# A change to a kernel

A Trainium2 kernel in raw Bass. Each change is traced through the code before it is run; then its result is given, and at the end why.

## The inputs

From the reference program:

~~~python
kernel_name = 'mk_seq_preln_d1_jaxref_r8_678c91'
~~~

The reference program's inputs, by name, type and shape:

~~~text
L0_attn_x: float32 [4, 512, 128]
L0_attn_wq: float32 [128, 128]
L0_attn_w_down: float32 [128, 64]
L0_attn_wk_up: float32 [64, 128]
L0_attn_wv_up: float32 [64, 128]
L0_attn_wo: float32 [128, 128]
L0_ffn_gate_w: float32 [8, 128]
L0_ffn_expert_bias: float32 [8]
L0_ffn_w1: float32 [8, 128, 352]
L0_ffn_w2: float32 [8, 352, 128]
L0_ffn_w3: float32 [8, 128, 352]
~~~

## The kernel

This version passes the check below. Parts that the changes do not touch are left out, as marked.

~~~python
from contextlib import ExitStack
import numpy as np
import concourse.bass as bass
from concourse import mybir
F32 = mybir.dt.float32
BF16 = mybir.dt.bfloat16
U32 = mybir.dt.uint32
I32 = mybir.dt.int32
ALU = mybir.AluOpType
ACT = mybir.ActivationFunctionType
AXX = mybir.AxisListType.X
P = 128
NB, T, E = 4, 512, 128
H = 16
# ... lines 15 to 18 left out
QT = T // P
NT = NB * QT
EPS = 1e-5
SCALE = 1.0 / float(np.sqrt(D))
# ... lines 23 to 25 left out
SHIFT_ROW = STEP * MASKS
ROWS = SHIFT_ROW + PARTS
BIG = 2.0 ** 126
HG = 4
NHG = H // HG
NU = NB * NHG
RING = 3
VR = 16
AUG = 32
NE, HID = 8, 352
# ... lines 36 to 44 stand in the diff
NM = len(UNITS)
def by_dimension(w):
    v = np.asarray(w).reshape(w.shape[0], H, D // 2, 2)
    own = v.transpose(0, 2, 3, 1).reshape(w.shape[0], E)
    swapped = v[..., ::-1].transpose(0, 2, 3, 1).reshape(w.shape[0], E)
    return np.stack([own, swapped], 1)
# ... lines 51 to 58 left out
def constants():
# ... lines 60 to 73 left out
    return {
        "c_rope": rope.reshape(P, 2 * T),
        "c_krows": np.tile(k_rows, (1, H)).astype(bf),
        "c_ones": np.ones((PARTS, H * T), np.float32).astype(bf),
        "c_qrows": np.tile(q_rows, (1, H)).astype(bf),
        "c_eye": np.eye(P, dtype=np.float32),
        "c_eye16": np.eye(P).astype(bf),
# ... lines 81 to 88 stand in the diff
    }
def build_block(nc, x, expert_bias, w1, w2, w3, out, l_wq, l_wkv, l_wo, l_gate,
                c_rope, c_krows, c_ones, c_qrows, c_eye, c_eye16, c_count, c_expert, c_table, c_dest, c_pad):
    ds = bass.ds
    with ExitStack() as ctx:
        def sb(name, shape, dt=F32):
            return ctx.enter_context(nc.sbuf_tensor(name, shape, dt))
        def ps(name, shape, dt=F32):
            return ctx.enter_context(nc.psum_tensor(name, shape, dt))
        def sem(name):
            return ctx.enter_context(nc.semaphore(name))
        q_dram = nc.dram_tensor("q_dram", (NB, PARTS, P, T), BF16, kind="Internal").ap()
        k_dram = nc.dram_tensor("k_dram", (NB, PARTS, P, T), BF16, kind="Internal").ap()
        rows_dram = nc.dram_tensor("rows_dram", ((NE + 1) * REGION, ROW), F32, kind="Internal").ap()
# ... lines 103 to 109 left out
        work = sb("work", [P, 8 * T])
# ... lines 111 to 114 left out
        attn = sb("attn", [P, QT, E])
# ... lines 116 to 121 left out
        eye = sb("eye", [P, P])
# ... lines 123 to 133 left out
        shiftT = sb("shiftT", [SR, 2, P], BF16)
        inverse_sums = sb("inverse_sums", [P, QT, HG, 1])
        gwT = sb("gwT", [P, NE])
# ... lines 137 to 146 stand in the diff
        place = sb("place", [P, 2, QT], U32)
# ... lines 148 to 155 stand in the diff
        w13 = [place_of(w, 1)[:, 0:NE * HID].rearrange("p (e n) -> p e n", e=NE) for w in range(2)]
        w2_sb = place_of(0, 2)[:, 0:NE * 3 * E].rearrange("p (e j n) -> p e j n", e=NE, j=3)
        y_sb = place_of(0, 0).rearrange("p (k t e) -> p k t e", k=2, e=E)
        assert max(NE * HID, NE * 3 * E, 2 * NT * E) <= SEQ
        block_area, cut = place_of(1, 2), [0]
        def of_block_area(*dims):
            a = cut[0]
            cut[0] += int(np.prod(dims))
            assert cut[0] <= SEQ
# ... lines 165 to 173 stand in the diff
        ps_b = ps("ps_b", [P, 4, T])
        ps_o = ps("ps_o", [P, T])
        ps_m = ps("ps_m", [P, T])
        ps_b2 = ps_b[:, :, :].rearrange("p (s w) t -> p s w t", s=2)
        shiftT_ps = ps_m[0:SR, 0:P // 2].bitcast(BF16)
        heads_ps = ps_m[:, :].rearrange("p (q a r) -> p q a r", q=QT, a=HG)
        x_loaded = [sem(f"x_loaded{b}") for b in range(NB)]
        wkv_loaded, wq_loaded, eye_loaded = sem("wkv_loaded"), sem("wq_loaded"), sem("eye_loaded")
        eye16_loaded = sem("eye16_loaded")
        rope_loaded, r_loaded = sem("rope_loaded"), sem("r_loaded")
        rows_loaded = [sem(f"rows_loaded{r}") for r in range(RING)]
        stats_done, moments_done, var_done = sem("stats_done"), sem("moments_done"), sem("var_done")
        half_set, rstd_done, xn_ready = sem("half_set"), sem("rstd_done"), sem("xn_ready")
        w_ready = sem("w_ready")
        xT_ps, xT_copied = sem("xT_ps"), sem("xT_copied")
        proj_done, rope_read = sem("proj_done"), sem("rope_read")
        q_step = sem("q_step")
        sum_done, part0_done, rest_done = sem("sum_done"), sem("part0_done"), sem("rest_done")
        part1_done, part2_done = sem("part1_done"), sem("part2_done")
        parts_saved = [[sem(f"q_saved{b}"), sem(f"k_saved{b}")] for b in range(NB)]
        group0_loaded = sem("group0_loaded")
        stack_loaded = [sem(f"stack_loaded{b}") for b in range(NB)]
        max_scores, max_read = sem("max_scores"), sem("max_read")
        shift_step = sem("shift_step")
        shift_loaded = [sem("shift_loaded0"), sem("shift_loaded1")]
        aug_filled = sem("aug_filled")
        scores_ready, exp_done, pv_done = sem("scores_ready"), sem("exp_done"), sem("pv_done")
        heads_copied, inv_done = sem("heads_copied"), sem("inv_done")
        bank_filled, bank_read = sem("bank_filled"), sem("bank_read")
        experts_loaded, pad_saved = sem("experts_loaded"), sem("pad_saved")
        stats2, moments2, var2, rstd2 = sem("stats2"), sem("moments2"), sem("var2"), sem("rstd2")
        xn2_ready, route_step, gate_exp = sem("xn2_ready"), sem("route_step"), sem("gate_exp")
# ... lines 206 to 216 stand in the diff
        block = ctx.enter_context(nc.Block())
        x_tiles = x.rearrange("b (t p) e -> p (b t) e", p=P)
        out_tiles = out.rearrange("b (t p) e -> p (b t) e", p=P)
# ... lines 220 to 227 left out
        def _(sp):
            sp.dma_start(x_sb[:, tiles(0), :], x_tiles[:, tiles(0), :]).then_inc(x_loaded[0], 16)
            sp.dma_start(wkv, l_wkv).then_inc(wkv_loaded, 16)
            sp.dma_start(x_sb[:, tiles(1), :], x_tiles[:, tiles(1), :]).then_inc(x_loaded[1], 16)
            def mask_rows(r):
                sp.dma_start(q_stack[PARTS:SHIFT_ROW:STEP, r, :], c_qrows).then_inc(rows_loaded[r], 16)
                sp.dma_start(k_stack[PARTS:SHIFT_ROW:STEP, r, :], c_krows).then_inc(rows_loaded[r], 16)
# ... lines 235 to 270 left out
            for u in range(NU):
                load_shift(u)
                for c in range(2, 6):
                    b, w = chain_batch(c), c % 2
                    if u == SAVE_AFTER[c]:
                        for part in range(PARTS):
                            sp.wait_ge((part0_done, part1_done, part2_done)[part], c + 1)
                            save_part(b, w, part)
                    if u == LOAD_AFTER[c]:
                        if b >= RING:
                            sp.wait_ge(pv_done, QT * NHG * (b - RING + 1))
                        sp.wait_ge(parts_saved[b][w], 16 * PARTS)
                        load_stack(b, w, every, stack_loaded[b])
                if u == 0:
                    sp.dma_start(x_sb[:, tiles(3), :], x_tiles[:, tiles(3), :]).then_inc(x_loaded[3], 16)
                if u == 1:
                    mask_rows(2)
                    sp.dma_start(rows_dram[NE * REGION:NE * REGION + P, :], c_pad).then_inc(pad_saved, 16)
                if u == 2:
                    for dst, src in ((wo_sb[:], l_wo), (gwT[:], l_gate),
# ... lines 291 to 313 stand in the diff
                    sp.dma_start(y_sb[:, k, tiles(b), :], y_tok[k, :, tiles(b), :]).then_inc(y_loaded[b], 16)
            for b in range(NB):
                sp.wait_ge(out_ready, b + 1)
                sp.dma_start(out_tiles[:, tiles(b), :], x_sb[:, tiles(b), :]).then_inc(out_saved, 16)
            sp.wait_ge(out_saved, 16 * NB)
        @block.gpsimd
        def _(pool):
# ... lines 321 to 357 left out
            def second_deviation(b):
                pool.wait_ge(var2, b + 1)
                nc.gpsimd.tensor_tensor(rstd[:, 0:QT], veps[:, 0:QT], half[:], ALU.pow).then_inc(rstd2, 1)
            def second_norm(b):
                pool.wait_ge(rstd2, b + 1)
                if b:
                    pool.wait_ge(bank_filled, filled("turn", b - 1))
                    pool.wait_ge(rows_ready, 2 * QT * b)
                for j in range(QT):
                    nc.gpsimd.tensor_scalar(xn2[:, j], x_sb[:, b * QT + j, :], moments[:, j, 0:1], rstd[:, j:j + 1],
                                            ALU.subtract, ALU.mult).then_inc(xn2_ready, 1)
            def send_rows(b):
                pool.wait_ge(place_ready, b + 1)
                for j in range(QT):
                    for k in range(2):
                        pool.wait_ge(rows_ready, (b * QT + j) * 2 + k + 1)
                        nc.gpsimd.indirect_dma_start(
                            out=rows_dram, out_offset=bass.IndirectOffsetOnAxis(ap=place[:, k, j:j + 1], axis=0),
                            in_=rows[:, k, j, :], in_offset=None).then_inc(rows_sent, 16)
# ... lines 377 to 383 left out
            normalise(2)
            split(2)
            split(3)
# ... lines 387 to 398 stand in the diff
                nc.gpsimd.indirect_dma_start(
# ... lines 400 to 405 stand in the diff
            act.dma_start(w_proj[:, 0:2, :].rearrange("p i e -> p (i e)"), l_wq).then_inc(wq_loaded, 16)
            act.dma_start(rope[:].rearrange("p k t -> p (k t)"), c_rope).then_inc(rope_loaded, 16)
            act.dma_start(eye16[:], c_eye16).then_inc(eye16_loaded, 16)
            def copy_xT(b, bank):
# ... lines 410 to 415 left out
                nc.scalar.copy(xT[:, b % 2, :], bank).then_inc(xT_copied if b < 2 else bank_read, 1)
            def round_part0(c):
# ... lines 418 to 421 left out
                nc.scalar.copy(chain_parts(c)[:, 0], split_area[:, 2]).then_inc(part0_done, 1)
# ... lines 423 to 431 left out
            def exponential(p):
# ... lines 433 to 437 left out
                nc.scalar.activation(prob[:, v % 2, 2 * j:2 * j + 2, 0:n], ps_b2[:, j, :, 0:n], ACT.Exp,
                                     scale=SCALE).then_inc(exp_done, 1)
# ... lines 440 to 450 left out
            def scale_rows(b):
                act.wait_ge(xn2_ready, QT * (b + 1))
                act.wait_ge(route_step, STEPS_PER_ROUTE * b + STEPS_TO_SCORES)
                if b:
                    act.wait_ge(rows_sent, 16 * 2 * QT * b)
                for j in range(QT):
                    for k in range(2):
                        nc.scalar.activation(rows[:, k, j, 0:E], xn2[:, j], ACT.Copy,
                                             scale=picked[:, 0, k, j:j + 1]).then_inc(rows_ready, 1)
            def load_experts(b):
                act.wait_ge(pv_done, QT * NHG * (b + 1))
                if b == 1:
                    for w, src in enumerate((w1, w3)):
                        act.dma_start(w13[w], src.rearrange("e k n -> k e n")).then_inc(experts_loaded, 16)
                else:
                    for j, (j0, nj) in enumerate(HJ):
                        act.dma_start(w2_sb[0:nj, :, j, :], w2[:, j0:j0 + nj, :].rearrange("e k n -> k e n")).then_inc(experts_loaded, 16)
            copy_xT(0, ps_o[:])
            round_part0(0)
            copy_v(0)
            round_part1(0)
            copy_xT(1, ps_o[:])
# ... lines 473 to 479 stand in the diff
                    round_part0(n)
                elif what == "round1":
                    round_part1(n)
                elif what == "v":
                    copy_v(n)
                elif what == "scores":
# ... lines 486 to 488 left out
                elif what == "attn":
                    copy_bank("attn", n, attnT)
                elif what == "turn":
                    copy_bank("turn", n, xn2T)
                elif what == "gate exp":
                    exp_gate(n)
                elif what == "scale":
# ... lines 496 to 528 stand in the diff
                dve.wait_ge(x_loaded[b], 16)
                if b:
                    dve.wait_ge(moments_done, QT * b)
# ... lines 532 to 538 left out
                nc.vector.tensor_scalar(veps[:, tiles(b)], moments[:, tiles(b), 1], EPS, None, ALU.add).then_inc(var_done, 1)
# ... lines 540 to 579 left out
            def split_maxima(u):
                own, done = negmax[:, u % 2], 4 * u
# ... lines 582 to 611 left out
            logits = per(ps_m[:, 0:QT * NE])
# ... lines 613 to 631 left out
            def second_norm(b):
                dve.wait_ge(rstd2, b + 1)
                dve.wait_ge(bank_filled, filled("turn", b - 1))
                dve.wait_ge(rows_ready, 2 * QT * b)
                for j in range(QT):
                    nc.vector.tensor_scalar(xn2[:, j], x_sb[:, b * QT + j, :], moments[:, j, 0:1], rstd[:, j:j + 1],
                                            ALU.subtract, ALU.mult).then_inc(xn2_ready, 1)
# ... lines 639 to 644 left out
            def choose(b):
# ... lines 646 to 667 left out
            def find_places(b):
# ... lines 669 to 678 left out
                dve.wait_ge(bank_read, filled("ranks", b))
            norm_stats(0)
            norm(0)
            dve.wait_ge(bank_filled, filled("wkv", 0))
            nc.vector.tensor_copy(w_proj[:, 2:5, :].rearrange("p i e -> p (i e)"), ps_m[:, 0:3 * E]).then_inc(bank_read, 1)
            norm_stats(1)
            dve.wait_ge(rope_loaded, 16)
            for b in range(2):
# ... lines 687 to 689 left out
                for i in (2, 3):
                    rotate(b, i, split_area[:, i % 2])
# ... lines 692 to 698 stand in the diff
                    split_maxima(n)
                elif what == "shift":
                    copy_shiftT(n)
                elif what == "stats":
                    norm_stats(n)
                elif what == "project":
# ... lines 705 to 707 left out
                elif what == "out":
                    add_residual(n)
                elif what == "norm2" and n == NB - 1:
                    second_norm(n)
                elif what == "logits":
                    gate_input(n)
                elif what == "choose":
# ... lines 715 to 778 stand in the diff
                dve.wait_ge(y_added, b + 1)
                nc.vector.tensor_tensor(x_sb[:, tiles(b), :], x_sb[:, tiles(b), :], y_sb[:, 1, tiles(b), :], ALU.add).then_inc(out_ready, 1)
        @block.tensor
        def _(pe):
# ... lines 783 to 785 left out
            def turn_x(b):
# ... lines 787 to 794 left out
                for j in range(QT):
                    last = nc.tensor.transpose(bank[:, j * P:(j + 1) * P], xn[:, j, :], eye[:])
# ... lines 797 to 810 left out
            def project_v(b):
                take_bank("v", b)
                for j in range(QT):
                    last = nc.tensor.matmul(ps_m[:, j * P:(j + 1) * P], xT[:, b % 2, j * P:(j + 1) * P], w_proj[:, 4], start=True, stop=True)
# ... lines 815 to 819 left out
            def max_unit(m):
# ... lines 821 to 835 left out
                for a in range(nh):
                    h = HG * hg + a0 + a
                    last = nc.tensor.matmul(ps_a[:, m % 2, a * keys:(a + 1) * keys], qs(b, h, qt * P, P, SHIFT_ROW),
# ... lines 839 to 846 left out
            def scores(p):
# ... lines 848 to 856 left out
                for a in range(2):
                    h = HG * hg + 2 * j + a
                    last = nc.tensor.matmul(ps_b2[:, j, a, 0:T - kt * P], ks(b, h, kt * P, P, ROWS),
                                            qs(b, h, kt * P, T - kt * P, ROWS), start=True, stop=True)
                last.then_inc(scores_ready, 1)
            def values(v):
# ... lines 863 to 871 left out
                for a in range(HG):
                    c = (kt * H + HG * hg + a) * VR
                    last = nc.tensor.matmul(ps_o[a * AUG:(a + 1) * AUG, kt * P:T], v_aug[:, b % 2, c:c + AUG],
                                            prob[:, v % 2, a, 0:T - kt * P], start=kt == 0, stop=kt == QT - 1)
                last.then_inc(pv_done, 1)
            def turn_heads(u):
                pe.wait_ge(heads_copied, u + 1)
                take_bank("heads", u)
                for j in range(QT):
                    last = nc.tensor.transpose(ps_m[:, j * P:(j + 1) * P], heads_sb[:, u % 2, j * P:(j + 1) * P], eye[:])
                last.then_inc(bank_filled, 1)
            def turn_attn(b):
                take_bank("attn", b)
                for j in range(QT):
                    last = nc.tensor.transpose(ps_m[:, j * P:(j + 1) * P], attn[:, j, :], eye[:])
                last.then_inc(bank_filled, 1)
            def out_project(b):
# ... lines 889 to 891 left out
                for j in range(QT):
                    last = nc.tensor.matmul(ps_m[:, j * P:(j + 1) * P], attnT[:, j * P:(j + 1) * P], wo_sb[:], start=True, stop=True)
                last.then_inc(bank_filled, 1)
            def turn_xn2(b):
                pe.wait_ge(xn2_ready, QT * (b + 1))
                take_bank("turn", b)
                for j in range(QT):
                    last = nc.tensor.transpose(ps_m[:, j * P:(j + 1) * P], xn2[:, j, :], eye[:])
                last.then_inc(bank_filled, 1)
            def gate_logits(b):
                take_bank("logits", b)
                for j in range(QT):
                    last = nc.tensor.matmul(ps_m[:, j * NE:(j + 1) * NE], xn2T[:, j * P:(j + 1) * P], gwT[:], start=True, stop=True)
                last.then_inc(bank_filled, 1)
            def ranks(b):
# ... lines 907 to 913 left out
                for j in range(QT):
                    last = nc.tensor.matmul(ps_m[:, QT * NE:QT * NE + NE], count[:, 1], taken[:, j * NE:(j + 1) * NE],
                                            start=(j == 0), stop=(j == QT - 1))
                last.then_inc(bank_filled, 1)
            pe.wait_ge(wkv_loaded, 16)
            nc.tensor.matmul(ps_m[:, 0:3 * E], wkv[:, 0:E], wkv[:, E:4 * E], start=True, stop=True).then_inc(bank_filled, 1)
            pe.wait_ge(eye_loaded, 16)
            for b in range(2):
                turn_x(b)
# ... lines 923 to 929 stand in the diff
                    transpose_shift(n)
                elif what == "scores":
                    scores(n)
                elif what == "values":
                    values(n)
                elif what == "heads":
# ... lines 936 to 942 left out
                elif what == "attn":
                    turn_attn(n)
                elif what == "out":
                    out_project(n)
                elif what == "turn":
                    turn_xn2(n)
                elif what == "logits":
# ... lines 950 to 1001 stand in the diff
LOAD_AFTER = {2: 4, 3: 5, 4: 8, 5: 9}
def stages():
    at = [(4 * (u + 1), "shift", u) for u in range(NU)] + [(4 * (u + 3) + 2, "heads", u) for u in range(NU - 1)]
    at += [(2, "stats", 2), (12, "stats", 3)]
    for b, x, first, rounds, v in ((2, 5, (6, 7, 9, 10), (9, 11, 13, 15), 25), (3, 19, (20, 21, 23, 24), (23, 25, 27, 29), 41)):
        at += [(x, "x", b), (v, "v", b)] + [(g, "project", 4 * b + i) for i, g in enumerate(first)]
        c = 2 + 2 * (b - 2)
        at += [(rounds[0], "round0", c), (rounds[1], "round1", c), (rounds[2], "round0", c + 1), (rounds[3], "round1", c + 1)]
    chain = ("attn", "out", "norm2", "turn", "logits", "gate exp", "choose", "scale", "ranks")
    for b, when in ((0, (27, 29, 31, 33, 35, 36, 37, 38, 39)), (1, (43, 45, 47, 49, 50, 51, 52, 53, 54)),
# ... lines 1012 to 1021 stand in the diff
        left = MAX_PER_STEP[kt] if s < NU else 0
        v = g - 2 * QT
        def maximum(more):
            nonlocal m
            if more:
                order.append(("max", m))
                m += 1
        maximum(left)
        order += [(what, n) for when, what, n in at if when == g]
        for j in range(2):
            if v >= 0:
                order.append(("scores", 2 * v + j))
            maximum(left > 1 + j)
        if v >= 1:
            order.append(("values", v - 1))
            if v % QT == 0:
                order.append(("gather", v // QT - 1))
        maximum(left > 3)
# ... lines 1040 to 1050 stand in the diff
STACK_DMAS = 16 * (PARTS + PARTS * PARTS)
STEPS_PER_ROUTE, STEPS_TO_SCORES = 18, 12
_PLAIN = ["L0_attn_x", "L0_ffn_expert_bias", "L0_ffn_w1", "L0_ffn_w2", "L0_ffn_w3"]
_LAID_OUT = ["L0_attn_wq", "L0_attn_w_down", "L0_attn_wk_up", "L0_attn_wv_up", "L0_attn_wo", "L0_ffn_gate_w"]
def kernel(**inputs):
# ... lines 1056 to 1059 left out
    for name in _PLAIN:
        a = np.ascontiguousarray(inputs[name])
        arrays[name] = a
        args.append(nc.dram_tensor(name, a.shape, mybir.dt.from_np(a.dtype), kind="ExternalInput").ap())
# ... lines 1064 to 1072 left out
~~~

## The check

Each version is built for the chip and then run in the instruction-level simulator with its race detector on. The run must end, and the outputs must be finite and agree with the reference within bounds. A version can fail by a data race, a semaphore race, a deadlock, NaN or inf, wrong values, a read of memory that it has not written, or a refusal by the build. The simulator fills memory that was never written with NaN and refuses most reads of bytes that still belong to an earlier tile.

## Change 1, to the kernel above

~~~diff
--- before.py
+++ after.py
@@ -36,9 +36,10 @@
 HJ = [(0, 128), (128, 128), (256, 96)]
 HP = 3 * P
 REGION = NB * T + P
-NBLK = -(-(2 * NB * T + NE * (P - 1)) // P)
-NBLK += -NBLK % 4
-NQ = NBLK // 4
+EARLY = (2 * (NB - 1) * T - NE * (P - 1)) // P // 4 * 4
+NBLK = (2 * NB * T + NE * (P - 1)) // P
+LATE = NBLK - EARLY
+LATE_ROOM = LATE + -LATE % 4
 ROW = E + 1
 NOWHERE = 1 << 20
 UNITS = ([(3, a, 1) for a in range(HG)] + [(2, a, 1) for a in range(HG)] + [(1, a, 2) for a in range(0, HG, 2)] + [(0, 0, HG)])
@@ -81,8 +82,8 @@
         "c_count": np.stack([np.triu(np.ones((P, P)), 1), np.ones((P, P))], 1).astype(bf),
         "c_expert": np.tile(np.stack([np.arange(NE), REGION * np.arange(NE)]).astype(np.float32), (P, 1, 1)),
         "c_table": np.concatenate([
-            np.repeat(np.arange(NBLK), NE), np.tril(np.ones((NE, NE))).ravel(), REGION * np.arange(NE),
-            np.arange(NBLK), np.tile(8.0 ** np.arange(4), NQ)]).astype(np.float32)[None],
+            np.repeat(np.arange(LATE_ROOM), NE), np.tril(np.ones((NE, NE))).ravel(), REGION * np.arange(NE + 1),
+            P * np.arange(LATE_ROOM), np.tile(8.0 ** np.arange(4), LATE_ROOM // 4)]).astype(np.float32)[None],
         "c_dest": (np.arange(2)[None, None] * NB * T + np.arange(NT)[None, :, None] * P
                    + np.arange(P)[:, None, None]).astype(np.int32),
         "c_pad": pad,
@@ -137,10 +138,15 @@
         bias_sb = sb("bias_sb", [P, NE])
         expert = sb("expert", [P, 2, NE])
         dest = sb("dest", [P, NT, 2], I32)
-        table_in = sb("table_in", [1, NBLK * NE + NE * NE + NE + 2 * NBLK])
+        table_in = sb("table_in", [1, LATE_ROOM * NE + NE * NE + NE + 1 + 2 * LATE_ROOM])
         free_row = sb("free_row", [1, NE], I32)
-        first_rows = sb("first_rows", [1, NBLK], I32)
-        experts = sb("experts", [1, NQ], I32)
+        first_rows = sb("first_rows", [1, EARLY + LATE_ROOM], I32)
+        experts = sb("experts", [1, (EARLY + LATE_ROOM) // 4], I32)
+        early = sb("early", [1, NE + 1])
+        begin = sb("begin", [1, NE + 1])
+        step = sb("step", [1, NE])
+        wide = sb("wide", [1, 2, LATE_ROOM, NE])
+        narrow = sb("narrow", [1, 8, LATE_ROOM])
         route = sb("route", [P, 12, QT * NE])
         taken = sb("taken", [P, QT * NE], BF16)
         picked = sb("picked", [P, 4, 2, QT])
@@ -148,8 +154,6 @@
         prob = work[:, :].rearrange("p (s g t) -> p s g t", s=2, g=HG)
         q_area = work[:, 0:4 * T].rearrange("p (k t) -> p k t", k=4)
         wkv = work[0:L, 4 * T:4 * T + 4 * E]
-        tables = work[0:1, 0:2 * NBLK * NE].rearrange("p (k n) -> p k n", k=2)
-        short = work[0:1, 2 * NBLK * NE:(2 * NE + 8) * NBLK].rearrange("p (k n) -> p k n", k=8)
         SEQ = H * T // 2
         area = stack[:, :, :, :].rearrange("p w r n -> p (w r n)").bitcast(F32)
         place_of = lambda w, r: area[:, (w * RING + r) * SEQ:(w * RING + r + 1) * SEQ]
@@ -165,9 +169,8 @@
             return block_area[:, a:cut[0]].rearrange("p (s n) -> p s n", s=dims[0])
         blk = of_block_area(4, ROW)
         blkT = of_block_area(2, P)
-        gate = of_block_area(2, HID)
-        hid = of_block_area(2, HID)
-        hidT = of_block_area(2, HP)
+        gate = of_block_area(2, HP)
+        hid = of_block_area(2, HP)
         y_rows = of_block_area(4, E)
         where = of_block_area(4, 1).bitcast(U32)
         ps_a = ps("ps_a", [P, 2, T])
@@ -206,11 +209,12 @@
         taken_ready, rows_ready, place_ready = sem("taken_ready"), sem("rows_ready"), sem("place_ready")
         best_found = sem("best_found")
         rows_sent = sem("rows_sent")
+        early_step, early_ready = sem("early_step"), sem("early_ready")
         table_step, table_ready = sem("table_step"), sem("table_ready")
         blk_loaded = [sem(f"blk_loaded{k}") for k in range(4)]
         where_done, blkT_ps, blkT_copied = sem("where_done"), sem("blkT_ps"), sem("blkT_copied")
         up_done, gate_done, hid_done = sem("up_done"), sem("gate_done"), sem("hid_done")
-        hidT_ps, hidT_copied, down_done, y_ready = sem("hidT_ps"), sem("hidT_copied"), sem("down_done"), sem("y_ready")
+        down_done, y_ready = sem("down_done"), sem("y_ready")
         y_sent = [sem(f"y_sent{k}") for k in range(4)]
         y_loaded = [sem(f"y_loaded{b}") for b in range(NB)]
         y_added, out_ready, out_saved = sem("y_added"), sem("out_ready"), sem("out_saved")
@@ -291,23 +295,34 @@
                                      (bias_sb[:], expert_bias.unsqueeze(0).to_broadcast([P, NE])),
                                      (count[:], c_count), (expert[:], c_expert), (table_in[:], c_table), (dest[:], c_dest)):
                         sp.dma_start(dst, src).then_inc(r_loaded, 16)
-            sp.wait_ge(table_ready, 1)
-            for e in range(0, NE, 2):
-                row = sp.value_load(free_row[0:1, e:e + 1], min_val=e * REGION, max_val=(e + 1) * REGION - P)
-                sp.dma_start(rows_dram[ds(row, P), :], c_pad).then_inc(pad_saved, 16)
+            def pad_even():
+                sp.wait_ge(table_ready, 1)
+                for e in range(0, NE, 2):
+                    row = sp.value_load(free_row[0:1, e:e + 1], min_val=e * REGION, max_val=(e + 1) * REGION - P)
+                    sp.dma_start(rows_dram[ds(row, P), :], c_pad).then_inc(pad_saved, 16)
             def load_block(n):
-                row = sp.value_load(first_rows[0:1, n:n + 1], min_val=0, max_val=NE * REGION)
-                sp.dma_start(blk[:, n % 4, :], rows_dram[ds(row, P), :]).then_inc(blk_loaded[n % 4], 16)
-            sp.wait_ge(table_ready, 2)
-            sp.wait_ge(rows_sent, 16 * 2 * NT)
-            sp.wait_ge(pad_saved, 16 * (NE + 1))
-            for n in range(NBLK):
+                if n == 0:
+                    sp.wait_ge(early_ready, 1)
+                    sp.wait_ge(rows_sent, 16 * 2 * QT * (NB - 1))
+                if n == EARLY:
+                    sp.wait_ge(table_ready, 2)
+                    sp.wait_ge(rows_sent, 16 * 2 * NT)
+                    sp.wait_ge(pad_saved, 16 * (NE + 1))
                 if n >= 4:
                     sp.wait_ge(blkT_ps, n - 3)
                     sp.wait_ge(where_done, n - 3)
-                load_block(n)
+                row = sp.value_load(first_rows[0:1, n:n + 1], min_val=0, max_val=NE * REGION)
+                sp.dma_start(blk[:, n % 4, :], rows_dram[ds(row, P), :]).then_inc(blk_loaded[n % 4], 16)
+            for what, n in LAST_STEPS:
+                if what == "early table":
+                    for k in range(4):
+                        load_block(k)
+                elif what == "turn blk" and n + 4 < NBLK:
+                    load_block(n + 4)
+                elif what == "pads":
+                    pad_even()
             for k in range(4):
-                sp.wait_ge(y_sent[k], 16 * (NBLK // 4))
+                sp.wait_ge(y_sent[k], 16 * len(range(k, NBLK, 4)))
             y_tok = y_dram.rearrange("(k t p) e -> k p t e", k=2, p=P)
             for b in range(NB):
                 for k in range(2):
@@ -387,12 +402,11 @@
             normalise(3)
             split(4)
             split(5)
-            for b in range(NB):
+            for b in range(NB - 1):
                 second_deviation(b)
-                if b < NB - 1:
-                    second_norm(b)
+                second_norm(b)
                 send_rows(b)
-            for n in range(NBLK):
+            def send_result(n):
                 k = n % 4
                 pool.wait_ge(where_done, n + 1)
                 pool.wait_ge(y_ready, n + 1)
@@ -400,6 +414,13 @@
                     out=y_dram, out_offset=bass.IndirectOffsetOnAxis(ap=where[:, k, :], axis=0),
                     in_=y_rows[:, k, :], in_offset=None, bounds_check=2 * NB * T - 1,
                     oob_is_err=False).then_inc(y_sent[k], 16)
+            for what, n in LAST_STEPS:
+                if what == "out":
+                    second_deviation(n)
+                elif what == "ranks":
+                    send_rows(n)
+                elif what == "down":
+                    send_result(n)
         @block.scalar
         def _(act):
             act.dma_start(eye[:], c_eye).then_inc(eye_loaded, 16)
@@ -473,7 +494,22 @@
             round_part0(1)
             copy_v(1)
             round_part1(1)
-            for what, n in STEPS:
+            def pad_odd():
+                act.wait_ge(table_ready, 1)
+                for e in range(1, NE, 2):
+                    row = act.value_load(free_row[0:1, e:e + 1], min_val=e * REGION, max_val=(e + 1) * REGION - P)
+                    act.dma_start(rows_dram[ds(row, P), :], c_pad).then_inc(pad_saved, 16)
+            def copy_blkT(n):
+                act.wait_ge(blkT_ps, n + 1)
+                if n >= 2:
+                    act.wait_ge(up_done, n - 1)
+                nc.scalar.copy(blkT[:, n % 2, :], ps_o[:, 0:P]).then_inc(blkT_copied, 1)
+            def silu(n):
+                act.wait_ge(up_done, n + 1)
+                if n >= 2:
+                    act.wait_ge(hid_done, n - 1)
+                nc.scalar.activation(gate[:, n % 2, :], ps_b[:, 2 * (n % 2), 0:HP], ACT.Silu).then_inc(gate_done, 1)
+            for what, n in STEPS + LAST_STEPS:
                 if what == "x":
                     copy_xT(n, ps_m[:])
                 elif what == "round0":
@@ -496,33 +532,12 @@
                     scale_rows(n)
                 elif what == "experts":
                     load_experts(n)
-            act.wait_ge(table_ready, 1)
-            for e in range(1, NE, 2):
-                row = act.value_load(free_row[0:1, e:e + 1], min_val=e * REGION, max_val=(e + 1) * REGION - P)
-                act.dma_start(rows_dram[ds(row, P), :], c_pad).then_inc(pad_saved, 16)
-            def copy_blkT(n):
-                act.wait_ge(blkT_ps, n + 1)
-                if n >= 2:
-                    act.wait_ge(up_done, n - 1)
-                nc.scalar.copy(blkT[:, n % 2, :], ps_o[:, 0:P]).then_inc(blkT_copied, 1)
-            def silu(n):
-                act.wait_ge(up_done, n + 1)
-                if n >= 2:
-                    act.wait_ge(hid_done, n - 1)
-                nc.scalar.activation(gate[:, n % 2, :], ps_b[:, 2 * (n % 2), 0:HID], ACT.Silu).then_inc(gate_done, 1)
-            def copy_hidT(n):
-                act.wait_ge(hidT_ps, n + 1)
-                if n >= 2:
-                    act.wait_ge(down_done, n - 1)
-                nc.scalar.copy(hidT[:, n % 2, :], ps_a[:, n % 2, 0:HP]).then_inc(hidT_copied, 1)
-            copy_blkT(0)
-            for n in range(NBLK):
-                if n + 1 < NBLK:
-                    copy_blkT(n + 1)
-                silu(n)
-                if n:
-                    copy_hidT(n - 1)
-            copy_hidT(NBLK - 1)
+                elif what == "pads":
+                    pad_odd()
+                elif what == "turn blk":
+                    copy_blkT(n)
+                elif what == "up":
+                    silu(n)
         @block.vector
         def _(dve):
             def norm_stats(b):
@@ -692,7 +707,85 @@
                 for i in (0, 1):
                     rotate(b, i, q_area[:, i % 2])
                 split_queries(b)
-            for what, n in STEPS:
+            n0 = LATE_ROOM * NE
+            block_no = table_in[:, 0:n0].rearrange("p (n e) -> p n e", e=NE)
+            up_to = table_in[:, n0:n0 + NE * NE].rearrange("p (e f) -> p e f", e=NE)
+            n1 = n0 + NE * NE + NE + 1
+            region = table_in[:, n0 + NE * NE:n1]
+            block_row = table_in[:, n1:n1 + LATE_ROOM]
+            place_value = table_in[:, n1 + LATE_ROOM:n1 + 2 * LATE_ROOM]
+            S = [narrow[:, k] for k in range(8)]
+            e1 = lambda k: S[k][:, 0:NE]
+            n_early, n_table = [0], [0]
+            def early_tabled(instruction):
+                n_early[0] += 1
+                instruction.then_inc(early_step, 1)
+                dve.wait_ge(early_step, n_early[0])
+            def tabled(instruction):
+                n_table[0] += 1
+                instruction.then_inc(table_step, 1)
+                dve.wait_ge(table_step, n_table[0])
+            def early_table():
+                nb = EARLY
+                early_tabled(nc.vector.memset(early[:], 0.0))
+                early_tabled(nc.vector.tensor_tensor(e1(0).bitcast(I32), expert[0:1, 1], region[:, 0:NE], ALU.subtract))
+                early_tabled(nc.vector.tensor_scalar(e1(1).bitcast(I32), e1(0).bitcast(I32), P.bit_length() - 1, None, ALU.logical_shift_right))
+                early_tabled(nc.vector.tensor_copy(e1(2), e1(1).bitcast(I32)))
+                early_tabled(nc.vector.tensor_tensor(wide[:, 0, 0:NE], up_to, e1(2).unsqueeze(1).to_broadcast([1, NE, NE]), ALU.mult))
+                early_tabled(nc.vector.tensor_reduce(e1(3), wide[:, 0, 0:NE], AXX, ALU.add))
+                early_tabled(nc.vector.tensor_scalar(e1(4), e1(3), float(EARLY), None, ALU.min))
+                early_tabled(nc.vector.tensor_copy(early[:, 0:1], e1(4)[:, 0:1]))
+                early_tabled(nc.vector.tensor_tensor(early[:, 1:NE], e1(4)[:, 1:NE], e1(4)[:, 0:NE - 1], ALU.subtract))
+                early_tabled(nc.vector.tensor_scalar(e1(5), early[:, 0:NE], -float(P), float(REGION), ALU.mult, ALU.add))
+                early_tabled(nc.vector.tensor_tensor(wide[:, 0, 0:nb], block_no[:, 0:nb], e1(4).unsqueeze(1).to_broadcast([1, nb, NE]), ALU.is_ge))
+                early_tabled(nc.vector.tensor_tensor(wide[:, 1, 0:nb], wide[:, 0, 0:nb], e1(5).unsqueeze(1).to_broadcast([1, nb, NE]), ALU.mult))
+                early_tabled(nc.vector.tensor_reduce(S[6][:, 0:nb], wide[:, 1, 0:nb], AXX, ALU.add))
+                nc.vector.tensor_tensor(first_rows[:, 0:nb], S[6][:, 0:nb], block_row[:, 0:nb], ALU.add).then_inc(early_ready, 1)
+                early_tabled(nc.vector.tensor_reduce(S[7][:, 0:nb], wide[:, 0, 0:nb], AXX, ALU.add))
+                early_tabled(nc.vector.tensor_tensor(S[0][:, 0:nb], S[7][:, 0:nb], place_value[:, 0:nb], ALU.mult))
+                early_tabled(nc.vector.tensor_reduce(S[1][:, 0:nb // 4], S[0][:, 0:nb].rearrange("p (g n) -> p g n", n=4), AXX, ALU.add))
+                nc.vector.tensor_copy(experts[:, 0:nb // 4], S[1][:, 0:nb // 4]).then_inc(early_ready, 1)
+                early_tabled(nc.vector.tensor_scalar(begin[:], early[:], float(P), None, ALU.mult))
+                early_tabled(nc.vector.tensor_tensor(begin[:], begin[:], region, ALU.add))
+                early_tabled(nc.vector.tensor_tensor(step[:], begin[:, 1:NE + 1], begin[:, 0:NE], ALU.subtract))
+            def late_table():
+                nc.vector.tensor_copy(free_row[:], expert[0:1, 1]).then_inc(table_ready, 1)
+                tabled(nc.vector.tensor_tensor(e1(0), expert[0:1, 1], region[:, 0:NE], ALU.subtract))
+                tabled(nc.vector.tensor_scalar(e1(1).bitcast(I32), e1(0), float(P - 1), None, ALU.add))
+                tabled(nc.vector.tensor_scalar(e1(2).bitcast(I32), e1(1).bitcast(I32), P.bit_length() - 1, None, ALU.logical_shift_right))
+                tabled(nc.vector.tensor_copy(e1(3), e1(2).bitcast(I32)))
+                tabled(nc.vector.tensor_tensor(e1(4), e1(3), early[:, 0:NE], ALU.subtract))
+                tabled(nc.vector.tensor_tensor(wide[:, 0, 0:NE], up_to, e1(4).unsqueeze(1).to_broadcast([1, NE, NE]), ALU.mult))
+                tabled(nc.vector.tensor_reduce(e1(5), wide[:, 0, 0:NE], AXX, ALU.add))
+                tabled(nc.vector.tensor_scalar(e1(6), e1(4), -float(P), None, ALU.mult))
+                tabled(nc.vector.tensor_tensor(e1(7), e1(6), step[:], ALU.add))
+                tabled(nc.vector.tensor_tensor(wide[:, 0], block_no, e1(5).unsqueeze(1).to_broadcast([1, LATE_ROOM, NE]), ALU.is_ge))
+                tabled(nc.vector.tensor_tensor(wide[:, 1], wide[:, 0], e1(7).unsqueeze(1).to_broadcast([1, LATE_ROOM, NE]), ALU.mult))
+                tabled(nc.vector.tensor_reduce(S[0], wide[:, 1], AXX, ALU.add))
+                tabled(nc.vector.tensor_tensor(S[1], S[0], block_row, ALU.add))
+                nc.vector.tensor_scalar(first_rows[:, EARLY:], S[1], begin[:, 0:1], float(NE * REGION),
+                                        ALU.add, ALU.min).then_inc(table_ready, 1)
+                tabled(nc.vector.tensor_reduce(S[2], wide[:, 0], AXX, ALU.add))
+                tabled(nc.vector.tensor_scalar(S[3], S[2], float(NE - 1), None, ALU.min))
+                tabled(nc.vector.tensor_tensor(S[4], S[3], place_value, ALU.mult))
+                tabled(nc.vector.tensor_reduce(S[5][:, 0:LATE_ROOM // 4], S[4].rearrange("p (g n) -> p g n", n=4), AXX, ALU.add))
+                nc.vector.tensor_copy(experts[:, EARLY // 4:], S[5][:, 0:LATE_ROOM // 4]).then_inc(table_ready, 1)
+            def keep_where(n):
+                k = n % 4
+                dve.wait_ge(blk_loaded[k], n // 4 * 16 + 16)
+                if n >= 4:
+                    dve.wait_ge(y_sent[k], n // 4 * 16)
+                nc.vector.tensor_copy(where[:, k, :], blk[:, k, E:E + 1].bitcast(U32)).then_inc(where_done, 1)
+            def product(n):
+                dve.wait_ge(gate_done, n + 1)
+                if n >= 2:
+                    dve.wait_ge(down_done, n - 1)
+                nc.vector.tensor_tensor(hid[:, n % 2, :], ps_b[:, 2 * (n % 2) + 1, 0:HP], gate[:, n % 2, :],
+                                        ALU.mult).then_inc(hid_done, 1)
+            def result(n):
+                dve.wait_ge(down_done, n + 1)
+                nc.vector.tensor_copy(y_rows[:, n % 4, :], ps_a[:, n % 2, 0:E]).then_inc(y_ready, 1)
+            for what, n in STEPS + LAST_STEPS:
                 if what == "max":
                     maximum(n)
                 elif what == "split":
@@ -715,64 +808,15 @@
                     choose(n)
                 elif what == "ranks":
                     find_places(n)
-            n_table = [0]
-            def tabled(instruction):
-                n_table[0] += 1
-                instruction.then_inc(table_step, 1)
-                dve.wait_ge(table_step, n_table[0])
-            n0 = NBLK * NE
-            block_no = table_in[:, 0:n0].rearrange("p (n e) -> p n e", e=NE)
-            up_to = table_in[:, n0:n0 + NE * NE].rearrange("p (e f) -> p e f", e=NE)
-            first_row = table_in[:, n0 + NE * NE:n0 + NE * NE + NE]
-            n1 = n0 + NE * NE + NE
-            block_no1 = table_in[:, n1:n1 + NBLK]
-            place_value = table_in[:, n1 + NBLK:n1 + 2 * NBLK]
-            wide = [tables[:, k].rearrange("p (n e) -> p n e", e=NE) for k in range(2)]
-            S = [short[:, k] for k in range(8)]
-            e1 = lambda k: S[k][:, 0:NE]
-            nc.vector.tensor_copy(free_row[:], expert[0:1, 1]).then_inc(table_ready, 1)
-            tabled(nc.vector.tensor_tensor(e1(0), expert[0:1, 1], first_row, ALU.subtract))
-            tabled(nc.vector.tensor_scalar(e1(1).bitcast(I32), e1(0), float(P - 1), None, ALU.add))
-            tabled(nc.vector.tensor_scalar(e1(2).bitcast(I32), e1(1).bitcast(I32), P.bit_length() - 1, None, ALU.logical_shift_right))
-            tabled(nc.vector.tensor_copy(e1(3), e1(2).bitcast(I32)))
-            in_blocks = e1(3)
-            tabled(nc.vector.tensor_tensor(wide[0][:, 0:NE], up_to, in_blocks.unsqueeze(1).to_broadcast([1, NE, NE]), ALU.mult))
-            tabled(nc.vector.tensor_reduce(e1(4), wide[0][:, 0:NE], AXX, ALU.add))
-            tabled(nc.vector.tensor_tensor(wide[0], block_no, e1(4).unsqueeze(1).to_broadcast([1, NBLK, NE]), ALU.is_ge))
-            tabled(nc.vector.tensor_reduce(S[5], wide[0], AXX, ALU.add))
-            tabled(nc.vector.tensor_tensor(wide[1], wide[0], in_blocks.unsqueeze(1).to_broadcast([1, NBLK, NE]), ALU.mult))
-            tabled(nc.vector.tensor_reduce(S[6], wide[1], AXX, ALU.add))
-            tabled(nc.vector.tensor_tensor(S[7], block_no1, S[6], ALU.subtract))
-            tabled(nc.vector.tensor_scalar(S[0], S[5], float(NE), float(P), ALU.is_lt, ALU.mult))
-            tabled(nc.vector.tensor_tensor(S[1], S[7], S[0], ALU.mult))
-            tabled(nc.vector.tensor_scalar(S[2], S[5], float(REGION), None, ALU.mult))
-            nc.vector.tensor_tensor(first_rows[:], S[1], S[2], ALU.add).then_inc(table_ready, 1)
-            tabled(nc.vector.tensor_scalar(S[3], S[5], float(NE - 1), None, ALU.min))
-            tabled(nc.vector.tensor_tensor(S[4], S[3], place_value, ALU.mult))
-            tabled(nc.vector.tensor_reduce(S[6][:, 0:NQ], S[4].rearrange("p (g n) -> p g n", n=4), AXX, ALU.add))
-            nc.vector.tensor_copy(experts[:], S[6][:, 0:NQ]).then_inc(table_ready, 1)
-            def keep_where(n):
-                k = n % 4
-                dve.wait_ge(blk_loaded[k], n // 4 * 16 + 16)
-                if n >= 4:
-                    dve.wait_ge(y_sent[k], n // 4 * 16)
-                nc.vector.tensor_copy(where[:, k, :], blk[:, k, E:E + 1].bitcast(U32)).then_inc(where_done, 1)
-            def product(n):
-                dve.wait_ge(gate_done, n + 1)
-                if n >= 2:
-                    dve.wait_ge(hidT_ps, n - 1)
-                nc.vector.tensor_tensor(hid[:, n % 2, :], ps_b[:, 2 * (n % 2) + 1, 0:HID], gate[:, n % 2, :],
-                                        ALU.mult).then_inc(hid_done, 1)
-            def result(n):
-                dve.wait_ge(down_done, n + 1)
-                nc.vector.tensor_copy(y_rows[:, n % 4, :], ps_a[:, n % 2, HP:HP + E]).then_inc(y_ready, 1)
-            for n in range(NBLK):
-                keep_where(n)
-                product(n)
-                if n >= 2:
-                    result(n - 2)
-            result(NBLK - 2)
-            result(NBLK - 1)
+                elif what == "early table":
+                    early_table()
+                elif what == "late table":
+                    late_table()
+                elif what == "up":
+                    keep_where(n)
+                    product(n)
+                elif what == "down":
+                    result(n)
             for b in range(NB):
                 dve.wait_ge(y_loaded[b], 32)
                 nc.vector.tensor_tensor(x_sb[:, tiles(b), :], x_sb[:, tiles(b), :], y_sb[:, 0, tiles(b), :], ALU.add).then_inc(y_added, 1)
@@ -923,7 +967,46 @@
                 for i in (2, 3, 0, 1):
                     project(b, i)
                 project_v(b)
-            for what, n in STEPS:
+            def turn_blk(n):
+                if n == 0:
+                    pe.wait_ge(heads_copied, NU)
+                pe.wait_ge(blk_loaded[n % 4], 16 * (n // 4 + 1))
+                if n:
+                    pe.wait_ge(blkT_copied, n)
+                nc.tensor.transpose(ps_o[:, 0:P], blk[:, n % 4, 0:E], eye[:]).then_inc(blkT_ps, 1)
+            of = []
+            def experts_of(p):
+                if p == 0:
+                    pe.wait_ge(early_ready, 2)
+                if p == EARLY // 4:
+                    pe.wait_ge(table_ready, 3)
+                packed = pe.value_load(experts[0:1, p:p + 1], min_val=0, max_val=NE ** 4 - 1)
+                return [(packed >> 3 * i) & (NE - 1) for i in range(4)]
+            def up(n):
+                if n == 0:
+                    pe.wait_ge(experts_loaded, 16 * 5)
+                    pe.wait_ge(exp_done, 2 * QT * NU)
+                if n % 4 == 0:
+                    of.extend(experts_of(n // 4))
+                pe.wait_ge(blkT_copied, n + 1)
+                if n >= 2:
+                    pe.wait_ge(hid_done, n - 1)
+                for w in range(2):
+                    for j, (j0, nj) in enumerate(HJ):
+                        last = nc.tensor.matmul(ps_b[0:nj, 2 * (n % 2) + w, j * P:(j + 1) * P], w13[w][:, ds(of[n], 1), j0:j0 + nj],
+                                                blkT[:, n % 2, :], start=True, stop=True)
+                last.then_inc(up_done, 1)
+            def down(n):
+                if n == 0:
+                    pe.wait_ge(max_read, NM * NU)
+                pe.wait_ge(hid_done, n + 1)
+                if n >= 2:
+                    pe.wait_ge(y_ready, n - 1)
+                for j, (j0, nj) in enumerate(HJ):
+                    last = nc.tensor.matmul(ps_a[:, n % 2, 0:E], hid[0:nj, n % 2, j * P:(j + 1) * P], w2_sb[0:nj, ds(of[n], 1), j, :],
+                                            start=(j == 0), stop=(j == 2))
+                last.then_inc(down_done, 1)
+            for what, n in STEPS + LAST_STEPS:
                 if what == "max":
                     max_unit(n)
                 elif what == "shift":
@@ -950,52 +1033,12 @@
                     gate_logits(n)
                 elif what == "ranks":
                     ranks(n)
-            def turn_blk(n):
-                pe.wait_ge(blk_loaded[n % 4], 16 * (n // 4 + 1))
-                if n:
-                    pe.wait_ge(blkT_copied, n)
-                nc.tensor.transpose(ps_o[:, 0:P], blk[:, n % 4, 0:E], eye[:]).then_inc(blkT_ps, 1)
-            def experts_of(p):
-                packed = pe.value_load(experts[0:1, p:p + 1], min_val=0, max_val=NE ** 4 - 1)
-                return [(packed >> 3 * i) & (NE - 1) for i in range(4)]
-            def up(n, e):
-                pe.wait_ge(blkT_copied, n + 1)
-                if n >= 2:
-                    pe.wait_ge(hid_done, n - 1)
-                for w in range(2):
-                    last = nc.tensor.matmul(ps_b[:, 2 * (n % 2) + w, 0:HID], blkT[:, n % 2, :], w13[w][:, ds(e, 1), :],
-                                            start=True, stop=True)
-                last.then_inc(up_done, 1)
-            def turn_hid(n):
-                pe.wait_ge(hid_done, n + 1)
-                if n >= 2:
-                    pe.wait_ge(y_ready, n - 1)
-                for j, (j0, nj) in enumerate(HJ):
-                    last = nc.tensor.transpose(ps_a[0:nj, n % 2, j * P:(j + 1) * P], hid[:, n % 2, j0:j0 + nj], eye[:])
-                last.then_inc(hidT_ps, 1)
-            def down(n, e):
-                pe.wait_ge(hidT_copied, n + 1)
-                for j, (j0, nj) in enumerate(HJ):
-                    last = nc.tensor.matmul(ps_a[:, n % 2, HP:HP + E], hidT[0:nj, n % 2, j * P:(j + 1) * P], w2_sb[0:nj, ds(e, 1), j, :],
-                                            start=(j == 0), stop=(j == 2))
-                last.then_inc(down_done, 1)
-            pe.wait_ge(experts_loaded, 16 * 5)
-            pe.wait_ge(table_ready, 3)
-            turn_blk(0)
-            of = []
-            for n in range(NBLK):
-                if n % 4 == 0:
-                    of += experts_of(n // 4)
-                if n + 1 < NBLK:
-                    turn_blk(n + 1)
-                up(n, of[n])
-                if n >= 1:
-                    turn_hid(n - 1)
-                if n >= 2:
-                    down(n - 2, of[n - 2])
-            turn_hid(NBLK - 1)
-            for n in (NBLK - 2, NBLK - 1):
-                down(n, of[n])
+                elif what == "turn blk":
+                    turn_blk(n)
+                elif what == "up":
+                    up(n)
+                elif what == "down":
+                    down(n)
 MAX_PER_STEP = (4, 3, 2, 2)
 assert sum(MAX_PER_STEP) == NM
 SAVE_AFTER = {2: 2, 3: 3, 4: 6, 5: 7}
@@ -1012,10 +1055,9 @@
                     (2, (59, 60, 61, 63, 64, 65, 65, 66, 67))):
         at += [(g, what, b) for g, what in zip(when, chain)]
     at += [(41, "experts", 1), (57, "experts", 2)]
-    last = [("heads", NU - 1)] + [(what, NB - 1) for what in chain]
-    return at, last
+    return at
 def steps():
-    at, last = stages()
+    at = stages()
     order, m = [], 0
     for g in range(QT * (NU + 2)):
         s, kt = divmod(g, QT)
@@ -1040,11 +1082,29 @@
         if s < NU and kt == QT - 1:
             order.append(("split", s))
     order += [("values", QT * NU - 1), ("gather", NU - 1)]
-    return order + last
-STEPS = steps()
+    return order
+def last_steps():
+    order, turned, done = [("early table", 0), ("heads", NU - 1), ("turn blk", 0)], 1, 0
+    def blocks(k):
+        nonlocal turned, done
+        for n in range(done, done + k):
+            if n + 1 < NBLK:
+                order.append(("turn blk", n + 1))
+            order.append(("up", n))
+            if n:
+                order.append(("down", n - 1))
+        done += k
+    for what, k in (("attn", 1), ("out", 1), ("norm2", 2), ("turn", 1), ("logits", 1), ("gate exp", 0), ("choose", 2),
+                    ("scale", 0), ("ranks", 1), ("late table", 0), ("pads", 1)):
+        blocks(k)
+        order.append((what, NB - 1))
+    blocks(NBLK - done)
+    order.append(("down", NBLK - 1))
+    return order
+STEPS, LAST_STEPS = steps(), last_steps()
 BANK_STAGES = ("shift", "heads", "x", "project", "v", "attn", "out", "turn", "logits", "ranks")
 BANK_USE = {use: n for n, use in enumerate(
-    [("wkv", 0), ("v", 0), ("v", 1)] + [(what, n) for what, n in STEPS if what in BANK_STAGES])}
+    [("wkv", 0), ("v", 0), ("v", 1)] + [(what, n) for what, n in STEPS + LAST_STEPS if what in BANK_STAGES])}
 def chain_batch(c):
     return c if c < 2 else 2 + (c - 2) // 2
 R_LOADS = 16 * 7
~~~

### Trace

1. The hunks, in order.
 - Constants: EARLY, NBLK, LATE and LATE_ROOM replace NBLK and NQ.
 - `c_table`: new lengths, `region` with NE+1 entries, `P *` block numbers.
 - SBUF: `table_in` resized; `first_rows` and `experts` now sized by EARLY + LATE_ROOM; `early`, `begin`, `step`, `wide`, `narrow` added; tables leave `work`.
 - Block area: `hidT` dropped; `gate` and `hid` widened to HP.
 - Semaphores: `early_step` and `early_ready` in; `hidT_ps` and `hidT_copied` out.
 - SP: loads and even pads follow LAST_STEPS.
 - Pool: `second_deviation(3)`, `send_rows(3)` and results follow LAST_STEPS.
 - ACT: pads, blkT copies and silu join the list; `copy_hidT` goes.
 - DVE: two tables, then product and result per step.
 - PE: `up` makes a transposed hidden result in ps_b; `down` uses `hid` directly, in ps_a.
 - Schedule: `last_steps()`, and BANK_USE over both lists.

2. Constants. EARLY = (3072-1016)//128//4*4 = 16. NBLK = 5112//128 = 39, LATE = 23, LATE_ROOM = 24. The sum of ceilings over 8 experts is at most floor((4096+1016)/128) = 39. After three batches the sum of floors is at least 2056/128, so 17 at least, covering 16. `c_table` is 192+64+9+24+24 = 313; `table_in` is 192+64+8+1+48 = 313. They agree.

3. Early table. e1(2) is floor(count/128), e1(4) is min(cumulative, 16), and `early` holds the differences with entry 8 zeroed by the memset. `first_rows[n]` = 128n + sum over passed experts of (2176 - 128*early). For expert j that is 2176j + 128(n - earlier blocks), as required. C_7 = 16 > n, so the index stays at most 7. Every dependent read follows an `early_tabled` wait.

4. Late table. Remaining blocks are ceil minus early. Row = begin[0] + 128n + sum(step_e - 128*late_e), which gives begin[j] + 128(n - C_{j-1}). Past the end it reaches at least 8*2176, and `ALU.min` holds it at the pad region. Largest need is 23 entries; entry 23 is never loaded. Packed experts use `min` NE-1, so at most 4095.

5. Is S[1] rewritten while the unwaited early `experts` copy reads it? Late e1(1) comes after product(0), which waits gate_done, hence up_done, and up(0) waited `early_ready` 2. S[6] is covered likewise through SP's `early_ready` 1 and blk_loaded. Both are ordered.

6. Could early blocks read rows not yet sent? SP waits rows_sent >= 16*2*4*3 = 384. Could batch 3's increments fill it? Pool reaches send_rows(3) only after send_result(0), which waits where_done and so blk_loaded, issued past that wait. The count is exact.

7. Do batch 3's sends or the pads hit rows being read? Early blocks read below the floor multiple of 128; later sends write from the batch-2 count upward, pads from the final count. Bytes are disjoint. Before the change, pads waited only table_ready while batch-3 sends could still be in flight into rows_dram, so disjoint runtime rows of one tensor are an accepted pattern here. Late loads wait table_ready 2, rows_sent 512 and pad_saved 16*9 = 144: 1 early + 4 SP + 4 ACT.

8. Deadlock around load_block(16). It is issued at "turn blk" 12. The counts before "pads" sum to 1+1+2+1+1+0+2+0+1+0+1 = 10, so turn blk 10 is the last one before it and SP has loaded up to block 14. `pad_even`, `pad_odd`, late table and send_rows(3) all precede turn blk 12 in each queue. No cycle there.

9. Pipeline by hand. PE: turn 0; turn 1, up 0; turn 2, up 1, down 0. up(0) waits blkT_copied 1. ACT copies blkT(1), then silu(0). DVE runs keep_where(0), product(0). For n=2, product waits down_done 1, from down(0), emitted earlier. load_block(4) waits blkT_ps 1 and where_done 1; DVE reaches up 0 needing only block 0. A middle trip, n=17: keep_where waits y_sent[1] 64, that is blocks 1, 5, 9, 13. Last: y_sent lengths are 10, 10, 10, 9, and down(38) closes the list.

10. Chain in the tail. second_deviation(3) sits at "out" in Pool after send_result(0); DVE's `second_norm(3)` comes two blocks later and waits rstd2 4. Pool blocks on no later step. ps_m keeps its order through BANK_USE with both lists.

11. PSUM handover. ps_o: turn_blk(0) waits heads_copied NU. ps_b: up(0) waits exp_done 2*4*16 = 128, all score reads. ps_a: down(0) waits max_read 11*16. After that up waits hid_done n-1, which implies silu n-2 too, and down waits y_ready n-1. No engine meets another in a bank.

12. Unwritten parts. Silu reads ps_b[:, ., 0:384], but columns 256:384 are written on 96 partitions only. Partitions 96-127 still hold scores, last written by a kt=1 matmul (width 384) over all 128 partitions. `start` clears bits, not data, per the Trainium skill's PSUM page, so the read is of written memory. Could those be masked -2^126 values? kt=1 columns 256:384 are query tile 3 against key tile 1, off the diagonal. The mask rows themselves are left out. `hid[0:nj]` never reads those products. The old hidT copy read a similar 96-of-128 region.

13. Groups in one bank. The three ps_b outputs each have start and stop in one matmul, so clearing bits costs nothing. `down` accumulates j=0..2 alone in its bank, K = 128, 128, 96, N = 128.

14. Operand roles. out[nj,128] = w13[K=128, nj].T @ blkT[K=128, 128]: hidden by token. `down`: hid[nj, tokens].T @ w2[nj, E]: token by E. The dynamic `ds(of[n], 1)` slice is now the stationary operand; the Trainium skill does not say a register address is barred there. Shapes are at most 128 stationary columns.

15. Space and reuse. Block area: 516+256+768+768+512+4 = 2824 <= 4096. It lies in ring slot 2, batch 2's k stack; rows_sent 384 implies batch 2's attention is finished. New tables add about 2 KB and `table_in` shrinks; the total cannot be formed. Semaphores stay level.

16. WAR on block buffers: hid is rewritten after down_done n-1, blkT after up_done n-1, gate after hid_done n-1, y_rows after keep_where's y_sent wait. All hold.

17. Weighing: no fault was found. The riskiest new access is the early block load beside batch 3's row sends, closed by the floor in `early_table` and `sp.wait_ge(rows_sent, 16 * 2 * QT * (NB - 1))`. Remaining doubt lies in the stationary dynamic slice and the conservatism of the race check. The version is expected to pass.

Verdict before the run: it passes the check (chance of passing: 80 in 100).

### Result

The version was refused by the build.

~~~text
AssertionError: a register-held lhsT / LDWEIGHTS address is not supported with float32 operands
  line 1130, in kernel: build_block(nc, *args, out, **consts)
  line 825, in build_block: @block.tensor
  line 1039, in _: up(n)
  line 996, in up: last = nc.tensor.matmul(ps_b[0:nj, 2 * (n % 2) + w, j * P:(j + 1) * P], w13[w][:, ds(of[n], 1), j0:j0 + nj],
~~~

## Trying a fix

The build says that a register-held lhsT address is not supported with float32 operands, and it points at the matmul in `up(n)`. There the change swapped the roles: `w13[w][:, ds(of[n], 1), j0:j0 + nj]` is now the stationary operand, while `blkT[:, n % 2, :]` moves. `of[n]` is cut out of a value loaded into a register, and the weights are F32. The old `up` had the register slice as the moving operand. `down` still does with `w2_sb`, so it needs no repair. A repair has to give `up` a fixed stationary address without bringing `hidT` back. Pool can copy the chosen expert's two slices into two alternating fixed buffers in `place_of(1, 0)`, which no printed view uses and which is finished with once all scores are read.

~~~diff
--- before.py
+++ after.py
@@ -162,4 +162,5 @@
         y_sb = place_of(0, 0).rearrange("p (k t e) -> p k t e", k=2, e=E)
         assert max(NE * HID, NE * 3 * E, 2 * NT * E) <= SEQ
+        w_now = place_of(1, 0)[:, 0:4 * HID].rearrange("p (s w n) -> p s w n", s=2, w=2)
         block_area, cut = place_of(1, 2), [0]
         def of_block_area(*dims):
@@ -211,4 +212,5 @@
         rows_sent = sem("rows_sent")
         early_step, early_ready = sem("early_step"), sem("early_ready")
+        w_fetched = [sem(f"w_fetched{k}") for k in range(2)]
         table_step, table_ready = sem("table_step"), sem("table_ready")
         blk_loaded = [sem(f"blk_loaded{k}") for k in range(4)]
@@ -415,6 +417,23 @@
                     in_=y_rows[:, k, :], in_offset=None, bounds_check=2 * NB * T - 1,
                     oob_is_err=False).then_inc(y_sent[k], 16)
+            chosen = []
+            def fetch_weights(n):
+                if n == 0:
+                    pool.wait_ge(experts_loaded, 16 * 5)
+                    pool.wait_ge(exp_done, 2 * QT * NU)
+                    pool.wait_ge(early_ready, 2)
+                if n == EARLY:
+                    pool.wait_ge(table_ready, 3)
+                if n % 4 == 0:
+                    packed = pool.value_load(experts[0:1, n // 4:n // 4 + 1], min_val=0, max_val=NE ** 4 - 1)
+                    chosen.extend([(packed >> 3 * i) & (NE - 1) for i in range(4)])
+                if n >= 2:
+                    pool.wait_ge(up_done, n - 1)
+                for w in range(2):
+                    nc.gpsimd.tensor_copy(w_now[:, n % 2, w:w + 1, :], w13[w][:, ds(chosen[n], 1), :]).then_inc(w_fetched[n % 2], 1)
             for what, n in LAST_STEPS:
-                if what == "out":
+                if what == "turn blk":
+                    fetch_weights(n)
+                elif what == "out":
                     second_deviation(n)
                 elif what == "ranks":
@@ -990,9 +1009,10 @@
                     of.extend(experts_of(n // 4))
                 pe.wait_ge(blkT_copied, n + 1)
+                pe.wait_ge(w_fetched[n % 2], 2 * (n // 2 + 1))
                 if n >= 2:
                     pe.wait_ge(hid_done, n - 1)
                 for w in range(2):
                     for j, (j0, nj) in enumerate(HJ):
-                        last = nc.tensor.matmul(ps_b[0:nj, 2 * (n % 2) + w, j * P:(j + 1) * P], w13[w][:, ds(of[n], 1), j0:j0 + nj],
+                        last = nc.tensor.matmul(ps_b[0:nj, 2 * (n % 2) + w, j * P:(j + 1) * P], w_now[:, n % 2, w, j0:j0 + nj],
                                                 blkT[:, n % 2, :], start=True, stop=True)
                 last.then_inc(up_done, 1)
~~~

Every stationary operand now has a fixed address. The two copies of block n count 2 on their buffer's own semaphore, and `up_done` n - 1 guards its reuse. The buffers take 1408 of 4096 columns. Pool fetches at "turn blk" n, after `send_result(n - 3)`, so no cycle appears. New risks are the register-held source in a Pool copy, Pool's registers, and any fault that the refusal hid in the two tables or the early loads. Chance of passing: 68 in 100.

The patched version passed the check.

The run confirms that the fixed buffers satisfy the build and that Pool may copy from a register-held source; the patched version was not run on a chip. That `place_of(1, 0)` is free rests partly on left-out stack lines. The patch cures the fault for the check and keeps `hidT` out. It gives up the direct use of `w13`: each block costs two Pool copies, on which `up` waits and behind which `send_result` queues.

## Why change 1 failed

The deciding rule comes from the builder's message: with float32 operands, the stationary operand of a matmul must not stand at a register-held address. The float32 part comes from `area`, which `w13` is cut from and which ends in `.bitcast(F32)`.

Before the change these lines were protected because `lhsT` was `blkT[:, n % 2, :]`, whose address is fixed when the kernel is built.

On a chip. The build refuses this version, so no program exists and nothing reaches a chip.

The trace in hindsight. Step 14 went wrong. It found the exact operand, "The dynamic `ds(of[n], 1)` slice is now the stationary operand", and then let it stand, although no rule or run that it named allows such an address with these operands. Step 17 kept it only as a doubt.

The printed code gave a warning. Both expert matmuls of the passing kernel hold the dynamic slice as rhs and pay for a separate transpose and copy, `turn_hid` and `copy_hidT`. The step checked shapes and roles but did not combine the new role with the dtype. The exact rule shows only in the message.

The trace expected no other fault, and the patched version, which keeps both tables and the early loads, showed none in the check.

To carry over. When a change swaps the two operands of a matmul, check which side holds a slice at a register-held index and its dtype: this builder refuses such an address in lhsT with float32 operands, while the same slice as rhs passed.
